# Two-branch attention layer with exponential smoothing, layer norms and feed-forward nets

A Trainium2 kernel in raw Bass, and a series of changes to it. Each change is traced through the code, then its result is given.

For each of four batches the kernel normalises `xn`, transposes and projects it, splits queries and keys into three bf16 parts, and stacks those parts through DRAM into `k_st` and `q_st` for score matmuls. Attention runs per branch, head group and query chunk: TensorE makes scores in three PSUM slots, ScalarE applies the exponential, TensorE accumulates into `o_bank`, and VectorE divides by the sum. Two feed-forward nets, the result and its normalisation follow chunk by chunk, while GpSimd and Sync issue the DMAs. Every order between engines, and between two VectorE instructions, is a counted semaphore wait; `Order` numbers uses of the four PSUM slots outside the scores and the nets, and `Steps` counts VectorE steps across loops. A first level subtracts a sampled maximum, and an "all" level reruns everything with the full maximum when a softmax sum exceeds a limit.

## The inputs

The reference program's inputs, by name, type and shape:

~~~text
L0_attn_x: float32 [4, 2048, 256]
L0_attn_wq1: float32 [128, 128]
L0_attn_bq1: float32 [128]
L0_attn_wk1: float32 [128, 128]
L0_attn_bk1: float32 [128]
L0_attn_wv1: float32 [128, 128]
L0_attn_bv1: float32 [128]
L0_attn_wo1: float32 [128, 128]
L0_attn_bo1: float32 [128]
L0_attn_wq2: float32 [128, 128]
L0_attn_bq2: float32 [128]
L0_attn_wk2: float32 [128, 128]
L0_attn_bk2: float32 [128]
L0_attn_wv2: float32 [128, 128]
L0_attn_bv2: float32 [128]
L0_attn_wo2: float32 [128, 128]
L0_attn_bo2: float32 [128]
L0_attn_g1: float32 [128]
L0_attn_be1: float32 [128]
L0_attn_g2: float32 [128]
L0_attn_be2: float32 [128]
L0_attn_w_ff1: float32 [1024, 256]
L0_attn_b_ff1: float32 [1024]
L0_attn_w_ff2: float32 [256, 1024]
L0_attn_b_ff2: float32 [256]
L0_attn_g_ff: float32 [256]
L0_attn_be_ff: float32 [256]
L0_ffn_W1: float32 [256, 1024]
L0_ffn_b1: float32 [1024]
L0_ffn_W2: float32 [1024, 256]
L0_ffn_b2: float32 [256]
~~~

## The kernel

This version passes the check below. Parts that the changes do not touch are left out, as marked.

~~~python
import numpy as np
import concourse.bass as bass
from concourse import mybir
from contextlib import ExitStack, contextmanager
from types import SimpleNamespace
B, S, D = 4, 2048, 256
DH = D // 2
HEADS, DK = 8, 16
FF = 1024
EPS = 1e-5
ALPHA, BETA = 0.1, 0.1
P = 128
TILES = S // P
CHUNK = 512
CHUNKS = S // CHUNK
CT = CHUNK // P
GROUPS = 2
GH = HEADS // GROUPS
ROW = P // GH
HB = FF // P
SLOT = 1024
SUM_LIMIT = 1e30
K_PART = [0, 1, 0, 2, 0, 1]
Q_PART = [0, 0, 1, 0, 2, 1]
STACK = DK * len(K_PART)
ROWS = STACK + 2
_WIDTHS = [("wqk", 4 * P), ("bqk", 4), ("wv", 2 * HEADS * ROW), ("bv", 2 * HEADS * ROW), ("wo", 2 * GROUPS * P),
           ("bo", 2 * DH), ("gamma", D), ("beta", D), ("gamma_ff", D), ("beta_ff", D), ("b_ff2", D), ("b2", D),
           ("b_ff1", HB), ("b1", HB), ("ident", P), ("holt", CHUNK), ("holt_state", 2 * CT), ("carry", CHUNK),
           ("carry_state", 2), ("own", HEADS)]
COLS, _at = {}, 0
for _name, _w in _WIDTHS:
    COLS[_name] = (_at, _at + _w)
    _at += _w
N_COLS = _at
SAMPLE = 32
MAX_USES = {"sample": TILES * HEADS * SAMPLE // SLOT, "all": HEADS * TILES * 2}
UNITS = GROUPS * CHUNKS
STEPS = 2 * TILES
LOADS = len(K_PART) * 2 + 2
class Steps:
    def __init__(self, eng, sem):
        self.eng, self.sem, self.base, self.n = eng, sem, 0, 0
    def __call__(self, instruction):
        self.n += 1
        return instruction.then_inc(self.sem, 1)
    def settle(self, wait=None):
        (wait or self.eng.wait_ge)(*(() if wait is None else (self.eng,)), self.sem, self.base + self.n)
    @contextmanager
    def over(self, times, per):
        base, n = self.base, self.n
        with self.eng.Fori(0, times) as i:
            self.base = base + i * per
            yield i
            assert self.n == n + per, (self.n - n, per)
        self.base, self.n = base, n + times * per
class Order:
    def __init__(self, mode):
        self.n = 0
        self.turn = self.take(4)
        self.branch = []
        for a in range(2):
            k = self.take(2)
            state = self.take(1) if a == 0 else None
            holt = self.take(2) if a == 0 else None
            self.branch.append(dict(k=k, state=state, holt=holt, v=self.take(4), q=self.take(2),
                                    max=self.take(MAX_USES[mode]), turn=self.take(1)))
        self.resid = self.take(2)
        self.out = [self.take(2), self.take(2)]
        self.uses = self.n
    def take(self, k):
        self.n += k
        return self.n - k
def build(nc, x, packed, w_ff, w_ffn, out, modes=("sample", "all")):
    f32, bf16, i32 = mybir.dt.float32, mybir.dt.bfloat16, mybir.dt.int32
    ALU, ACT, AX = mybir.AluOpType, mybir.ActivationFunctionType, mybir.AxisListType
    ds = bass.ds
    ctx = ExitStack()
    with ctx:
        def sb(name, shape, dt=f32):
            return ctx.enter_context(nc.sbuf_tensor(name, shape, dt))
        def dram(name, shape, dt):
            return nc.dram_tensor(name, shape, dt, kind="Internal").ap()
# ... lines 84 to 86 left out
        xt = sb("xt", [P, 2, S])
        xt_hi = sb("xt_hi", [P, S])
        att = xt
        v_sb = sb("v_sb", [P, 2, TILES, HEADS, ROW])
        p_sb = sb("p_sb", [P, 4, SLOT])
        k_st = sb("k_st", [P, HEADS, S], bf16)
        q_st = sb("q_st", [P, HEADS, S], bf16)
        scratch = sb("scratch", [P, SLOT])
        k_diag = sb("k_diag", [P, 2, HEADS, SAMPLE], bf16)
        negmax = sb("negmax", [P, HEADS, TILES])
        halfmax = sb("halfmax", [P, P, 2])
        negmax_t = sb("negmax_t", [P, 2, P], bf16)
        state = sb("state", [2, CHUNKS, DH])
        stats = sb("stats", [P, TILES, 6])
        mv = sb("mv", [P, TILES, 2])
        rs = sb("rs", [P, 3, TILES])
        sums = sb("sums", [P, B * 2 * UNITS])
        top = sb("top", [P, 1])
        top_row = sb("top_row", [1, P])
        again = sb("again", [1, 1], i32)
        part_dram = dram("part_dram", (2, 2, 3, P, S), bf16)
        m_dram = dram("m_dram", (2, 2, HEADS, S), bf16)
        ones_dram = dram("ones_dram", (2, GH, S), bf16)
        ffn_dram = dram("ffn_dram", (B, P, TILES, D), f32)
        def c(name):
            return con[:, COLS[name][0]:COLS[name][1]]
        wqk = c("wqk").rearrange("p (i n) -> p i n", i=4)
        bqk = c("bqk")
        wv = c("wv").rearrange("p (a n) -> p a n", a=2)
        bv = c("bv").rearrange("p (a n) -> p a n", a=2)
        wo = c("wo").rearrange("p (a g n) -> p a g n", a=2, g=GROUPS)
        bo = c("bo").rearrange("p (a n) -> p a n", a=2)
        ident = c("ident")
        holt = c("holt")
        holt_state = c("holt_state").rearrange("p (j i) -> p j i", i=2)
        carry = c("carry")[0:2, :]
        carry_state = c("carry_state")[0:2, :]
        def rows(name, k):
            lo, hi = COLS[name]
            return con[:, lo:hi].rearrange("p (k n) -> p k n", k=1).broadcast_to([P, k, hi - lo])
# ... lines 127 to 134 left out
        def chunk(i):
            return tail[:, i * SLOT:(i + 1) * SLOT].rearrange("p (t n) -> p t n", t=CT)
# ... lines 137 to 139 left out
        def net(flat):
            return (flat[:, 0:2 * FF].rearrange("p (k n) -> p k n", k=2),
                    flat[:, 2 * FF:4 * FF].rearrange("p (m n) -> p m n", m=HB))
        slot = [ctx.enter_context(nc.psum_tensor(f"slot{i}", [P, SLOT], f32)) for i in range(4)]
        o_bank = [slot[3][:, i * CHUNK:(i + 1) * CHUNK] for i in range(2)]
        def sem(name):
            return ctx.enter_context(nc.semaphore(name))
        consts_in = sem("consts_in")
        ones_made = sem("ones_made")
        ones_out = sem("ones_out")
        added = sem("added")
        checked = sem("checked")
        flagged = sem("flagged")
        held = sem("held")
        def semaphores(level):
            def new(name):
                return sem(f"{name}_{level}")
            return SimpleNamespace(
                x_in=new("x_in"),
                xn_ready=new("xn_ready"),
                xn_used=new("xn_used"),
                work_made=new("work_made"),
                work_read=new("work_read"),
                state_saved=new("state_saved"),
                state_made=new("state_made"),
                first_part=new("first_part"),
                parts_ready=new("parts_ready"),
                k_out=new("k_out"),
                q_out=new("q_out"),
                diag_ready=new("diag_ready"),
                all_ready=new("all_ready"),
                negmax_ready=new("negmax_ready"),
                negmax_parts=new("negmax_parts"),
                m_out=new("m_out"),
                stack_in=[new(f"stack_in_{g}") for g in range(GROUPS)],
                scores_made=new("scores_made"),
                exp_done=new("exp_done"),
                pv_done=new("pv_done"),
                o_read=new("o_read"),
                nets_in=new("nets_in"),
                hid_made=new("hid_made"),
                hid_read=new("hid_read"),
                net_done=new("net_done"),
                second_in=new("second_in"),
                second_ready=new("second_ready"),
                second_out=new("second_out"),
                y_ready=new("y_ready"),
                yt_made=new("yt_made"),
                yt_saved=new("yt_saved"),
                ff_read=new("ff_read"),
                back_in=new("back_in"),
                o_ready=new("o_ready"),
                stored=new("stored"),
                step=new("dve_steps"),
            )
        def hold(eng, semaphore, value):
            eng.wait_ge(semaphore, value)
            eng.sem_inc(held, 1)
        def batches(eng, prologue, middle, last):
            prologue(0)
            with eng.Fori(0, B - 1) as b:
                middle(b)
            last(B - 1)
        def net_number(b, cc, which):
            if isinstance(b, int) and b == -1:
                return cc
            if isinstance(b, int) and b == B - 1:
                return CHUNKS + 2 * CHUNKS * b + cc
            return CHUNKS + 2 * CHUNKS * b + 2 * cc + (1 - which)
        x_v = x.rearrange("b (t p) d -> b p t d", p=P)
        out_v = out.rearrange("b (t p) d -> b p t d", p=P)
        def one(dram_v, b, cc):
            return dram_v[ds(b, 1), :, ds(cc * CT, CT), :].rearrange("b p t d -> p (b t) d")
        block = ctx.enter_context(nc.Block())
        levels = [(mode, Order(mode), semaphores(n)) for n, mode in enumerate(modes)]
        def run(program, eng):
            program(eng, *levels[0])
            if len(levels) > 1:
                eng.wait_ge(flagged, 1)
                flag = eng.value_load(again[0:1, 0:1], min_val=0, max_val=1)
                with eng.If(flag > 0):
                    program(eng, *levels[1])
        def sync_program(sp, mode, order, s):
            def load_x(b):
                for i in range(CHUNKS):
                    sp.dma_start(xn[:, i * CT:(i + 1) * CT, :], one(x_v, b, i)).then_inc(s.x_in, 16)
            def load_net(dst, src):
                sp.dma_start(dst, src).then_inc(s.nets_in, 16)
            def prologue(b):
                for a in range(2):
                    br = 2 * b + a
                    for which, (parts, out) in enumerate(((k_parts, s.k_out), (q_parts, s.q_out))):
                        hold(sp, s.parts_ready, 4 * br + 2 * which + 2)
                        sp.dma_start(part_dram[a, which].rearrange("i p s -> p i s"), parts).then_inc(out, 16)
                    hold(sp, s.negmax_parts, br + 1)
                    sp.dma_start(m_dram[a].rearrange("i h (t n) -> (h t) i n", t=TILES), negmax_t[:, :, :]).then_inc(s.m_out, 16)
            def results(b, cc):
                n = CHUNKS * b + cc
                hold(sp, s.o_ready, n + 1)
                sp.dma_start(x4, one(ffn_dram, b, cc)).then_inc(s.back_in, 16)
                hold(sp, s.o_ready, n + 2)
                sp.dma_start(one(out_v, b, cc), o4).then_inc(s.stored, 16)
            def attended(b):
                hold(sp, s.pv_done, 2 * UNITS * TILES * (b + 1) + 2)
            def middle(b):
                hold(sp, s.xn_used, b + 1)
                load_x(b + 1)
                attended(b)
                load_net(w_ffn_sb, w_ffn)
                load_net(w_ff_sb, w_ff)
                prologue(b + 1)
                hold(sp, s.second_out, 16 * CHUNKS * (b + 1))
                with sp.Fori(0, CHUNKS) as cc:
                    results(b, cc)
            def last(b):
                attended(b)
                load_net(w_ff_sb, w_ff)
                with sp.Fori(0, CHUNKS) as cc:
                    results(b, cc)
# ... lines 259 to 261 left out
            batches(sp, prologue, middle, last)
            sp.wait_ge(s.second_out, 16 * CHUNKS * B)
            sp.wait_ge(s.stored, 16 * (CHUNKS * B + 1))
        @block.sync
        def _(sp):
            sp.dma_start(con[:, :], packed).then_inc(consts_in, 16)
            sp.wait_ge(ones_made, 1)
            sp.dma_start(ones_dram, q_st[0:2, 0:GH, :]).then_inc(ones_out, 16)
            run(sync_program, sp)
        def pool_program(pool, mode, order, s):
            def second_net(b, cc):
                n = CHUNKS * b + cc
                hold(pool, s.second_out, 16 * n)
                pool.dma_start(second, one(x_v, b, cc)).then_inc(s.second_in, 16)
                hold(pool, s.second_ready, n + 2)
                pool.dma_start(one(ffn_dram, b, cc), second).then_inc(s.second_out, 16)
            def fill(b, a, g):
                heads = slice(GH * g, GH * (g + 1))
                for which, (stack, parts) in enumerate(((k_st, K_PART), (q_st, Q_PART))):
                    for r, part in enumerate(parts):
                        src = part_dram[a, which, part, DK * GH * g:DK * GH * (g + 1), :].rearrange("(h d) s -> d h s", d=DK)
                        pool.dma_start(stack[DK * r:DK * (r + 1), heads, :], src).then_inc(s.stack_in[g], 16)
                pool.dma_start(k_st[STACK:ROWS, heads, :], ones_dram).then_inc(s.stack_in[g], 16)
                pool.dma_start(q_st[STACK:ROWS, heads, :], m_dram[a, :, heads, :]).then_inc(s.stack_in[g], 16)
            def first_fill(b):
                hold(pool, s.k_out, 16 * 2 * (b + 1) + 16)
                hold(pool, s.q_out, 16 * 2 * (b + 1) + 16)
                hold(pool, s.m_out, 32 * (b + 1))
                hold(pool, s.second_out, 16 * CHUNKS * (b + 1))
                fill(b, 0, 0)
            def prologue(b):
                with pool.Fori(0, CHUNKS) as cc:
                    second_net(b, cc)
                first_fill(b)
                fill(b, 0, 1)
                residual(b)
            def residual(b):
                hold(pool, s.work_made, b * order.uses + order.branch[0]["holt"] + 2)
                pool.wait_ge(s.y_ready, CHUNKS * b + 1)
                pool.tensor_tensor(resid[:, :, 0:DH], xn[:, :, 0:DH], bo[:, 0:1, :].broadcast_to([P, TILES, DH]), ALU.add)\
                    .then_inc(s.xn_used, 1)
            def refill(b):
                for g in range(GROUPS):
                    hold(pool, s.pv_done, TILES * (2 * UNITS * b + CHUNKS * (g + 1)) + 2)
                    fill(b, 1, g)
            def middle(b):
                refill(b)
                hold(pool, s.pv_done, TILES * (2 * UNITS * b + UNITS + CHUNKS) + 2)
                with pool.Fori(0, CHUNKS) as cc:
                    second_net(b + 1, cc)
                first_fill(b + 1)
                residual(b + 1)
                hold(pool, s.stored, 16 * (CHUNKS * (b + 1) + 1))
                fill(b + 1, 0, 1)
            def last(b):
                refill(b)
            batches(pool, prologue, middle, last)
        @block.gpsimd
        def _(pool):
            pool.memset(q_st[0:2, 0:GH, :], 1.0).then_inc(ones_made, 1)
            pool.wait_ge(consts_in, 16)
            pool.wait_ge(ones_out, 16)
            run(pool_program, pool)
        def scalar_program(act, mode, order, s):
            def prologue(b):
                for a in range(2):
                    br = 2 * b + a
                    at = order.branch[a]
                    for which, (parts, first) in enumerate(((k_parts, at["k"]), (q_parts, at["q"]))):
                        act.wait_ge(s.q_out if which else s.k_out, 16 * (br + 1))
                        if which == 1 and a == 1:
                            act.wait_ge(s.work_made, b * order.uses + order.branch[0]["turn"])
                        for i in range(2):
                            act.wait_ge(s.work_made, b * order.uses + first + i + 1)
                            act.activation(parts[:, 0, i * SLOT:(i + 1) * SLOT], slot[(first + i) % 4][:, :], ACT.Identity,
                                           bias=bqk[:, 2 * a + which:2 * a + which + 1]).then_inc(s.first_part, 1)
            def activate(b, cc, which):
                n = net_number(b, cc, which)
                act.wait_ge(s.net_done, n + 1)
                bias = c("b1") if which else c("b_ff1")
                for m in range(HB):
                    act.wait_ge(s.hid_made, HB * n + m + 1)
                    act.activation(hidden[:, m, :], slot[m // 2 % 2][:, (m % 2) * CHUNK:(m % 2 + 1) * CHUNK], ACT.Relu,
                                   bias=bias[:, m:m + 1]).then_inc(s.hid_read, 1)
            def attention(b):
                for half in range(2 * GROUPS):
                    with act.Fori(0, CHUNKS // 2) as pair:
                        for i in range(2):
                            u = 2 * UNITS * b + CHUNKS * half + 2 * pair + i
                            for n in range(STEPS):
                                act.wait_ge(s.scores_made, STEPS * u + n + 1)
                                if n % 2 == 0:
                                    act.wait_ge(s.pv_done, TILES * u + n // 2 + 1)
                                act.activation(p_sb[:, n % 4, :], slot[n % 3][:, :], ACT.Exp, scale=0.25).then_inc(s.exp_done, 1)
            def first(b):
                prologue(b)
                hold(act, s.k_out, 16 * 2 * (b + 1) + 16)
                with act.Fori(0, CHUNKS) as cc:
                    activate(-1, cc, 1)
            def middle(b):
                attention(b)
                prologue(b + 1)
                hold(act, s.k_out, 16 * 2 * (b + 2) + 16)
                with act.Fori(0, CHUNKS) as cc:
                    activate(b, cc, 1)
                    activate(b, cc, 0)
            def last(b):
                attention(b)
                with act.Fori(0, CHUNKS) as cc:
                    activate(b, cc, 0)
# ... lines 372 to 377 left out
        def _(act):
            act.wait_ge(consts_in, 16)
            run(scalar_program, act)
        NEWTON = 4
        RSQRT_STEPS = 3 + 3 * NEWTON
        def vector_program(dve, mode, order, s):
# ... lines 384 to 410 left out
            def norm_steps(n):
                return 3 * n + RSQRT_STEPS
            def layer_norm(b):
                dve.wait_ge(s.x_in, 16 * CHUNKS * (b + 1))
                tiles = [xn[:, t, :] for t in range(TILES)]
                normalise(tiles, tiles)
                dve.memset(state[:, :, :], 0.0).then_inc(s.xn_ready, 1)
                dve.wait_ge(s.xn_ready, b + 1)
                dve.tensor_copy(state[0:1, 0, :], xn[0:1, 0, 0:DH]).then_inc(s.state_saved, 1)
            def prologue(b):
                w0 = b * order.uses
                def made(j):
                    dve.wait_ge(s.work_made, w0 + j + 1)
                for j in range(4):
                    made(j)
                    dst = (xt[:, 0, :] if j < 2 else xt_hi[:, :])[:, (j % 2) * SLOT:(j % 2 + 1) * SLOT]
                    dve.tensor_copy(dst, slot[j][:, :]).then_inc(s.work_read, 1)
                dve.wait_ge(s.o_read, 2 * UNITS * b + 2)
                for a in range(2):
                    br = 2 * b + a
                    at = order.branch[a]
                    def split(which, parts, first):
                        for i in range(2):
                            lo, hi = i * SLOT, (i + 1) * SLOT
                            dve.wait_ge(s.first_part, 4 * br + 2 * which + i + 1)
                            dve.scalar_tensor_tensor(scratch[:, :], slot[(first + i) % 4][:, :], bqk[:, 2 * a + which:2 * a + which + 1],
                                                     parts[:, 0, lo:hi], ALU.add, ALU.subtract).then_inc(s.work_read, 1)
                            dve.wait_ge(s.work_read, w0 + first + i + 1 + 4)
                            step(dve.tensor_copy(parts[:, 1, lo:hi], scratch[:, :]))
                            step.settle()
                            dve.tensor_tensor(parts[:, 2, lo:hi], scratch[:, :], parts[:, 1, lo:hi], ALU.subtract).then_inc(s.parts_ready, 1)
                            dve.wait_ge(s.parts_ready, 4 * br + 2 * which + i + 1)
# ... lines 443 to 449 left out
                    if at["holt"] is not None:
# ... lines 451 to 455 left out
                        for i in range(2):
                            made(at["holt"] + i)
                            dve.tensor_copy(xt[:, 1, i * SLOT:(i + 1) * SLOT], slot[(at["holt"] + i) % 4][:, :]).then_inc(s.work_read, 1)
                    for i in range(4):
                        made(at["v"] + i)
                        dve.tensor_tensor(v_sb[:, a, 4 * i:4 * (i + 1), :, :].rearrange("p t h n -> p t (h n)"),
                                          slot[(at["v"] + i) % 4][:, :].rearrange("p (t n) -> p t n", t=4),
                                          bv[:, a:a + 1, :].broadcast_to([P, 4, HEADS * ROW]), ALU.add).then_inc(s.work_read, 1)
                    split(1, q_parts, at["q"])
                    if mode == "sample":
                        for i in range(4):
                            made(at["max"] + i)
                            ins = dve.tensor_reduce(negmax[:, :, 4 * i:4 * (i + 1)].rearrange("p h t -> p t h"),
                                                    slot[(at["max"] + i) % 4][:, :].rearrange("p (t h k) -> p t h k", h=HEADS, k=SAMPLE),
                                                    AX.X, ALU.max, negate=True)
                            ins.then_inc(s.work_read, 1)
                    else:
                        for h in range(HEADS):
                            dve.wait_ge(s.work_made, w0 + at["max"] + 2 * TILES * h)
                            for i in range(2):
                                dve.tensor_scalar(k_all[:, i, :], k_parts[:, i, :], c("own")[:, h:h + 1], None, ALU.mult)\
                                    .then_inc(s.all_ready, 1)
                            with dve.Fori(0, TILES // 2) as pair:
                                for i in range(4):
                                    j = at["max"] + 2 * TILES * h + i
                                    dve.wait_ge(s.work_made, w0 + j + 4 * pair + 1)
                                    dve.reduce_max(halfmax[:, ds(2 * pair + (TILES * h + i // 2), 1), i % 2], slot[j % 4][:, :], AX.X)\
                                        .then_inc(s.work_read, 1)
                        dve.wait_ge(s.work_read, w0 + at["turn"] + 4)
                        dve.tensor_reduce(negmax[:, :, :].rearrange("p h t -> p (h t)"), halfmax[:, :, :], AX.X, ALU.max, negate=True)\
                            .then_inc(s.negmax_ready, 1)
                    made(at["turn"])
                    src = slot[at["turn"] % 4][:, 0:P]
                    if a == 1 or not isinstance(b, int):
                        dve.wait_ge(s.m_out, 16 * br)
                    step(dve.tensor_copy(negmax_t[:, 0, :], src))
                    step.settle()
                    dve.tensor_tensor(negmax_t[:, 1, :], src, negmax_t[:, 0, :], ALU.subtract).then_inc(s.negmax_parts, 1)
                    dve.wait_ge(s.negmax_parts, br + 1)
                    dve.sem_inc(s.work_read, 1)
            def residual(b):
                for i in range(2):
                    j = order.resid + i
                    dve.wait_ge(s.work_made, b * order.uses + j + 1)
                    dve.tensor_tensor(resid[:, 8 * i:8 * (i + 1), DH:D], slot[j % 4][:, :].rearrange("p (t n) -> p t n", t=8),
                                      bo[:, 1:2, :].broadcast_to([P, 8, DH]), ALU.add).then_inc(s.work_read, 1)
            PER_UNIT = 3
            def attention(b, next_norm):
                den, rden = scratch[:, 0:CHUNK], scratch[:, CHUNK:]
                for a in range(2):
                    for g in range(GROUPS):
                        with step.over(CHUNKS // 2, 2 * PER_UNIT) as pair:
                            for i in range(2):
                                u = 2 * UNITS * b + UNITS * a + CHUNKS * g + 2 * pair + i
                                hold(dve, s.pv_done, TILES * (u + 1) + 2)
                                step(dve.stream_shuffle(den, o_bank[i], [DK] * 32))
                                step.settle()
                                step(dve.reciprocal(rden, den))
                                step(dve.reduce_max(sums[:, ds(u, 1)], den, AX.X))
                                step.settle()
                                dve.tensor_tensor(att[:, g, ds((2 * pair + i) * CHUNK, CHUNK)], o_bank[i], rden, ALU.mult)\
                                    .then_inc(s.o_read, 1)
                                dve.wait_ge(s.o_read, u + 1 + 2)
                        if a == 0 and g == 0 and next_norm:
                            layer_norm(b + 1)
                    for i in range(2):
                        j = order.out[a] + i
                        if a == 0 and i == 0:
                            dve.wait_ge(s.xn_used, b + 1)
                        dve.wait_ge(s.work_made, b * order.uses + j + 1)
                        half = resid[:, 8 * i:8 * (i + 1), a * DH:(a + 1) * DH]
                        dve.tensor_tensor(half, slot[j % 4][:, :].rearrange("p (t n) -> p t n", t=8), half, ALU.add)\
                            .then_inc(s.work_read, 1)
                dve.wait_ge(s.work_read, (b + 1) * order.uses + 4)
            def second_net(b, n, number):
                dve.wait_ge(s.second_in, 16 * (n + 1))
                dve.wait_ge(s.net_done, number + 2)
                step(dve.tensor_tensor(second, slot[3][:, :].rearrange("p (t n) -> p t n", t=CT), second, ALU.add))
                step.settle()
                dve.tensor_tensor(second, second, rows("b2", CT), ALU.add).then_inc(s.second_ready, 1)
            def first_y(b, cc):
                n = CHUNKS * b + cc
                srcs = [resid[:, ds(cc * CT + t, 1), a * DH:(a + 1) * DH].rearrange("p t n -> p (t n)")
                        for t in range(CT) for a in range(2)]
                normalise(srcs, [y4[:, t, a * DH:(a + 1) * DH] for t in range(CT) for a in range(2)])
                step(dve.tensor_tensor(y4, y4, rows("gamma", CT), ALU.mult))
                step.settle()
                dve.tensor_tensor(y4, y4, rows("beta", CT), ALU.add).then_inc(s.y_ready, 1)
                dve.wait_ge(s.y_ready, n + 2)
            def finish(b, cc, number):
                n = CHUNKS * b + cc
                dve.wait_ge(s.stored, 16 * (n + 1))
                dve.wait_ge(s.net_done, number + 2)
                dve.tensor_tensor(o4, slot[2][:, :].rearrange("p (t n) -> p t n", t=CT), y4, ALU.add).then_inc(s.ff_read, 1)
                dve.wait_ge(s.ff_read, n + 2)
                step(dve.tensor_tensor(o4, o4, rows("b_ff2", CT), ALU.add))
                step.settle()
# ... lines 553 to 559 left out
            def transposed_y(n):
                dve.wait_ge(s.yt_made, n + 1)
                dve.tensor_copy(yt_sb, slot[2][:, :]).then_inc(s.yt_saved, 1)
            per_last = norm_steps(8) + 1 + 1 + norm_steps(4) + 1
            per_chunk = per_last + 1
            def first(b):
                layer_norm(b)
                prologue(b)
                with step.over(CHUNKS, 1) as cc:
                    second_net(b, CHUNKS * b + cc, net_number(-1, cc, 1))
                residual(b)
            def middle(b):
                attention(b, True)
                prologue(b + 1)
                with step.over(CHUNKS, per_chunk) as cc:
                    first_y(b, cc)
                    second_net(b + 1, CHUNKS * (b + 1) + cc, net_number(b, cc, 1))
                    transposed_y(CHUNKS * b + cc)
                    finish(b, cc, net_number(b, cc, 0))
                residual(b + 1)
            def last(b):
                attention(b, False)
                with step.over(CHUNKS, per_last) as cc:
                    first_y(b, cc)
                    transposed_y(CHUNKS * b + cc)
                    finish(b, cc, net_number(b, cc, 0))
            dve.sem_inc(s.work_read, 4)
            dve.sem_inc(s.o_read, 2)
            for semaphore in (s.second_ready, s.y_ready, s.ff_read, s.o_ready):
                dve.sem_inc(semaphore, 1)
            first(0)
            per_middle = (2 * GROUPS * (CHUNKS // 2) * 2 * PER_UNIT + norm_steps(16)) + (2 * 4 + 2) + CHUNKS * per_chunk
            with step.over(B - 1, per_middle) as b:
                middle(b)
            last(B - 1)
        @block.vector
        def _(dve):
            dve.wait_ge(consts_in, 16)
            dve.tensor_tensor(c("b2"), c("b2"), c("beta_ff"), ALU.add).then_inc(added, 1)
            dve.wait_ge(added, 1)
            if len(levels) > 1:
                def check():
                    s = levels[0][2]
                    dve.wait_ge(s.second_out, 16 * CHUNKS * B)
                    dve.wait_ge(s.stored, 16 * (CHUNKS * B + 1))
                    dve.reduce_max(top[:, :], sums[:, :], AX.X).then_inc(added, 1)
                    dve.wait_ge(checked, 1)
                    dve.reduce_max(top_row[:, 0:1], slot[0][0:1, 0:P], AX.X).then_inc(added, 1)
                    dve.wait_ge(added, 3)
                    dve.tensor_scalar(again[:, :], top_row[:, 0:1], SUM_LIMIT, None, ALU.is_gt).then_inc(flagged, 1)
                vector_program(dve, *levels[0])
                check()
                dve.wait_ge(flagged, 1)
                flag = dve.value_load(again[0:1, 0:1], min_val=0, max_val=1)
                with dve.If(flag > 0):
                    vector_program(dve, *levels[1])
            else:
                vector_program(dve, *levels[0])
        def tensor_program(pe, mode, order, s):
            def prologue(b):
                w0 = b * order.uses
                def free(j):
                    pe.wait_ge(s.work_read, w0 + j + 1)
                def transpose8(j, src):
                    for t in range(8):
                        mm = pe.transpose(slot[j % 4][:, t * P:(t + 1) * P], src(t), ident)
                    mm.then_inc(s.work_made, 1)
                pe.wait_ge(s.work_read, w0 + 4)
                pe.wait_ge(s.xn_ready, b + 1)
                for j in range(4):
                    transpose8(j, lambda t: xn[:, 8 * (j % 2) + t, (j // 2) * DH:(j // 2 + 1) * DH])
                for a in range(2):
                    br = 2 * b + a
                    at = order.branch[a]
                    def project(which, first):
                        for i in range(2):
                            free(first + i)
                            for k in range(2):
                                mm = pe.matmul(slot[(first + i) % 4][:, k * CHUNK:(k + 1) * CHUNK], wqk[:, 2 * a + which, :],
                                               xt[:, a, (2 * i + k) * CHUNK:(2 * i + k + 1) * CHUNK], start=True, stop=True)
                            mm.then_inc(s.work_made, 1)
                    pe.wait_ge(s.work_read, w0 + (2 if a == 0 else order.branch[0]["holt"] + 2) + 4)
                    project(0, at["k"])
                    if at["holt"] is not None:
                        pe.wait_ge(s.work_read, w0 + 4 + 4)
                        for k in range(CHUNKS):
                            j = at["holt"] + k // 2
# ... lines 647 to 685 left out
                    else:
# ... lines 687 to 699 left out
                        pe.wait_ge(s.negmax_ready, br + 1)
                    pe.wait_ge(s.work_read, w0 + at["turn"] + 4)
                    pe.transpose(slot[at["turn"] % 4][:, 0:P], negmax[:, :, :].rearrange("p h t -> p (h t)"), ident).then_inc(s.work_made, 1)
            def net_hidden(number, w1, src):
                for m in range(HB):
                    pe.wait_ge(s.hid_read, HB * number + m + 1)
                    for k in range(2):
                        mm = pe.matmul(slot[m // 2 % 2][:, (m % 2) * CHUNK:(m % 2 + 1) * CHUNK], w1[:, k, m * P:(m + 1) * P],
                                       src(k), start=(k == 0), stop=(k == 1))
                    mm.then_inc(s.hid_made, 1)
            def net_out(number, sl, w2):
                for t in range(CT):
                    for m in range(HB):
                        if t == 0:
                            pe.wait_ge(s.hid_read, HB * number + m + 1 + 4)
                        mm = pe.matmul(sl[:, t * D:(t + 1) * D], hidden[:, m, t * P:(t + 1) * P], w2[:, m, :],
                                       start=(m == 0), stop=(m == HB - 1))
                mm.then_inc(s.net_done, 1)
            def second_net(b, cc, number):
                w1, w2 = net(w_ffn_sb)
                net_hidden(number, w1, lambda k: (xt[:, 0, :] if k == 0 else xt_hi[:, :])[:, ds(cc * CHUNK, CHUNK)])
                pe.wait_ge(s.second_ready, CHUNKS * b + cc + 1)
                net_out(number, slot[3], w2)
            def first_net(b, cc, number):
                n = CHUNKS * b + cc
                w1, w2 = net(w_ff_sb)
                pe.wait_ge(s.y_ready, n + 2)
                pe.wait_ge(s.ff_read, n + 1)
                for k in range(2):
                    for t in range(CT):
                        mm = pe.transpose(slot[2][:, k * CHUNK + t * P:k * CHUNK + (t + 1) * P], y4[:, t, k * P:(k + 1) * P], ident)
                mm.then_inc(s.yt_made, 1)
                pe.wait_ge(s.yt_saved, n + 1)
                net_hidden(number, w1, lambda k: yt2[:, k, :])
                net_out(number, slot[2], w2)
            def residual(b):
                pe.wait_ge(s.hid_read, HB * CHUNKS * (2 * b + 1) + 4)
                pe.wait_ge(s.y_ready, CHUNKS * b + 1)
                pe.wait_ge(s.ff_read, CHUNKS * b + 1)
                pe.wait_ge(s.second_ready, CHUNKS * (b + 1) + 1)
                for i in range(2):
                    j = order.resid + i
                    for t in range(8):
                        mm = pe.transpose(slot[j % 4][:, t * P:(t + 1) * P], xt[:, 1, (8 * i + t) * P:(8 * i + t + 1) * P], ident)
                    mm.then_inc(s.work_made, 1)
                pe.wait_ge(s.work_read, b * order.uses + order.resid + 2 + 4)
            def attention(b):
                w0 = b * order.uses
                for a in range(2):
                    for g in range(GROUPS):
                        hold(pe, s.stack_in[g], 16 * LOADS * (2 * b + a + 1))
                        with pe.Fori(0, CHUNKS // 2) as pair:
                            for i in range(2):
                                u = 2 * UNITS * b + UNITS * a + CHUNKS * g + 2 * pair + i
                                def scores(kt):
                                    for n in (2 * kt, 2 * kt + 1):
                                        pe.wait_ge(s.exp_done, STEPS * u + {0: -1, 1: 0, 2: 0}.get(n, n - 2) + 3)
                                        for k in range(2):
                                            h = GH * g + 2 * (n % 2) + k
                                            mm = pe.matmul(slot[n % 3][:, k * CHUNK:(k + 1) * CHUNK], k_st[0:ROWS, h, kt * P:(kt + 1) * P],
                                                           q_st[0:ROWS, h, ds((2 * pair + i) * CHUNK, CHUNK)], start=True, stop=True)
                                        mm.then_inc(s.scores_made, 1)
                                scores(0)
                                for kt in range(TILES):
                                    if kt + 1 < TILES:
                                        scores(kt + 1)
                                    if kt == 0:
                                        pe.wait_ge(s.o_read, u + 1)
                                    pe.wait_ge(s.exp_done, STEPS * u + 2 * kt + 2 + 3)
                                    for j in range(GH):
                                        n = 2 * kt + j // 2
                                        mm = pe.matmul(o_bank[i][ROW * j:ROW * (j + 1), :], v_sb[:, a, kt, GH * g + j, :],
                                                       p_sb[:, n % 4, (j % 2) * CHUNK:(j % 2 + 1) * CHUNK],
                                                       start=(kt == 0), stop=(kt == TILES - 1), skip_group_check=True)
                                    mm.then_inc(s.pv_done, 1)
                    pe.wait_ge(s.o_read, 2 * UNITS * b + UNITS * (a + 1) + 2)
                    for i in range(2):
                        j = order.out[a] + i
                        for t in range(8):
                            for g in range(GROUPS):
                                tok = 8 * i + t
                                mm = pe.matmul(slot[j % 4][:, t * P:(t + 1) * P], att[:, g, tok * P:(tok + 1) * P], wo[:, a, g, :],
                                               start=(g == 0), stop=(g == GROUPS - 1))
                        mm.then_inc(s.work_made, 1)
                    pe.wait_ge(s.work_read, w0 + order.out[a] + 2 + 4)
            def first(b):
                prologue(b)
                pe.wait_ge(s.work_read, b * order.uses + order.resid + 4)
                hold(pe, s.nets_in, 16)
                with pe.Fori(0, CHUNKS) as cc:
                    second_net(b, cc, net_number(-1, cc, 1))
                residual(b)
            def middle(b):
                attention(b)
                prologue(b + 1)
                pe.wait_ge(s.work_read, (b + 1) * order.uses + order.resid + 4)
                hold(pe, s.nets_in, 16 * (2 * b + 3))
                with pe.Fori(0, CHUNKS) as cc:
                    second_net(b + 1, cc, net_number(b, cc, 1))
                    first_net(b, cc, net_number(b, cc, 0))
                residual(b + 1)
            def last(b):
                attention(b)
                hold(pe, s.nets_in, 16 * 2 * B)
                with pe.Fori(0, CHUNKS) as cc:
                    first_net(b, cc, net_number(b, cc, 0))
            pe.sem_inc(s.pv_done, 2)
            pe.sem_inc(s.net_done, 1)
            batches(pe, first, middle, last)
        @block.tensor
        def _(pe):
            pe.wait_ge(consts_in, 16)
            tensor_program(pe, *levels[0])
            if len(levels) > 1:
                pe.wait_ge(added, 2)
                pe.transpose(slot[0][0:1, 0:P], top[:, :], ident).then_inc(checked, 1)
                pe.wait_ge(flagged, 1)
                flag = pe.value_load(again[0:1, 0:1], min_val=0, max_val=1)
                with pe.If(flag > 0):
                    tensor_program(pe, *levels[1])
def smoothing_tables():
    a = np.array([[1 - ALPHA, 1 - ALPHA], [-BETA * ALPHA, 1 - BETA * ALPHA]])
    cx = np.array([ALPHA, BETA * ALPHA])
    power = [np.eye(2)]
    for _ in range(CHUNK):
# ... lines 825 to 832 left out
def kernel(**inputs):
# ... lines 834 to 838 left out
    def put(name, a):
        lo, hi = COLS[name]
        packed[:a.shape[0], lo:hi] = a.reshape(a.shape[0], hi - lo)
    def by_partition(a):
        return np.broadcast_to(a.reshape(1, -1), (P, a.size))
# ... lines 844 to 869 left out
    def net(w1, w2):
        return np.concatenate([w1.reshape(2, P, FF).transpose(1, 0, 2).reshape(P, -1),
                               w2.reshape(HB, P, D).transpose(1, 0, 2).reshape(P, -1)], 1)
# ... lines 873 to 879 left out
    args = [nc.dram_tensor(k, a.shape, mybir.dt.from_np(a.dtype), kind="ExternalInput").ap() for k, a in arrays.items()]
    out = nc.dram_tensor("out", (B, S, D), mybir.dt.float32, kind="ExternalOutput").ap()
# ... lines 882 to 884 left out
~~~

## The check

Each version is built for the chip and then run in the instruction-level simulator with its race detector on. The run must end, and the outputs must be finite and agree with the reference within bounds. A version can fail by a data race (a PSUM bank conflict among them), a semaphore race, a deadlock, NaN or inf, wrong values, a read of memory that it has not written, or a refusal by the build. The simulator fills memory that was never written with NaN and refuses most reads of bytes that still belong to an earlier tile.

## Change 1, to the kernel above

~~~diff
--- before.py
+++ after.py
@@ -306,7 +306,6 @@
                     fill(b, 1, g)
             def middle(b):
                 refill(b)
-                hold(pool, s.pv_done, TILES * (2 * UNITS * b + UNITS + CHUNKS) + 2)
                 with pool.Fori(0, CHUNKS) as cc:
                     second_net(b + 1, cc)
                 first_fill(b + 1)
@@ -735,14 +734,14 @@
             def residual(b):
                 pe.wait_ge(s.hid_read, HB * CHUNKS * (2 * b + 1) + 4)
                 pe.wait_ge(s.y_ready, CHUNKS * b + 1)
-                pe.wait_ge(s.ff_read, CHUNKS * b + 1)
-                pe.wait_ge(s.second_ready, CHUNKS * (b + 1) + 1)
                 for i in range(2):
                     j = order.resid + i
                     for t in range(8):
                         mm = pe.transpose(slot[j % 4][:, t * P:(t + 1) * P], xt[:, 1, (8 * i + t) * P:(8 * i + t + 1) * P], ident)
                     mm.then_inc(s.work_made, 1)
                 pe.wait_ge(s.work_read, b * order.uses + order.resid + 2 + 4)
+                pe.wait_ge(s.ff_read, CHUNKS * b + 1)
+                pe.wait_ge(s.second_ready, CHUNKS * (b + 1) + 1)
             def attention(b):
                 w0 = b * order.uses
                 for a in range(2):
~~~

The change removes the pool's `hold` on `pv_done` before `second_net` in `middle`, and moves the tensor engine's waits on `ff_read` and `second_ready` in `residual` below its transposes. Two things are to be checked: whether the later holds keep `second` and the refilled stacks from being overwritten early, and whether `slot[2]` has been read by `finish` before `residual` transposes into it.

`refill` issues `fill(b, 1, 0)`, 14 loads into heads 0 to 3 of `k_st` and `q_st`, and then `fill(b, 1, 1)`. `first_fill` holds on `s.second_out` directly before `fill(b, 0, 0)`, so `second` shares bytes with group 0's stacks. For b = 0 the deleted hold asked `pv_done` for 16 * 12 + 2 = 194, which TensorE reaches only after `stack_in[0]` is at 448 and branch 1 has read group 0. What remains is `refill`'s 130, the end of branch 0, and `second_out` at 64, met by the prologue's stores. The later holds follow the load. The DMA page says that two DMAs on one queue are not ordered in their writes, so the load into `second` writes stack bytes that `fill(b, 1, 0)` may still be writing.

`order.resid` is 33, so `residual` writes slots 1 and 2. In `residual(1)` only `hid_read` and `y_ready` now precede the transposes, and `finish` may still be reading `slot[2]`. That second race comes after `attention(0)`, during which the Pool load is already issued.

Verdict: it fails with a data race.

Result: the version failed with a data race.

~~~text
RaceCondition: Single-core race (core 0)
WRITE(q_st) without proper synchronization with prior op WRITE(q_st) that updates stack_in_0_0 to 336, but this WRITE only waited on stack_in_0_0 >= 224. Both are SDMA packets (numbered per (queue, engine) ring, over the whole run, in the order their producers registered them): prior is packets on SWDGE queue 0 (qPoolDynamic) engines 0,1,2,3,4,5,6,7,8,9,10,11,12,13,14,15 (#42 on engine 0); current is packets on SWDGE queue 0 (qPoolDynamic) engines 0,1,2,3,4,5,6,7,8,9,10,11,12,13,14,15 (#64 on engine 0): the two DMAs spray these bytes over their engines differently (or the simulator does not kn [cut]
[cut]
~~~

## Change 2, to the kernel above

~~~diff
--- before.py
+++ after.py
@@ -526,7 +526,6 @@
                         half = resid[:, 8 * i:8 * (i + 1), a * DH:(a + 1) * DH]
                         dve.tensor_tensor(half, slot[j % 4][:, :].rearrange("p (t n) -> p t n", t=8), half, ALU.add)\
                             .then_inc(s.work_read, 1)
-                dve.wait_ge(s.work_read, (b + 1) * order.uses + 4)
             def second_net(b, n, number):
                 dve.wait_ge(s.second_in, 16 * (n + 1))
                 dve.wait_ge(s.net_done, number + 2)
@@ -743,6 +742,8 @@
                         mm = pe.transpose(slot[j % 4][:, t * P:(t + 1) * P], xt[:, 1, (8 * i + t) * P:(8 * i + t + 1) * P], ident)
                     mm.then_inc(s.work_made, 1)
                 pe.wait_ge(s.work_read, b * order.uses + order.resid + 2 + 4)
+                pe.wait_ge(s.ff_read, CHUNKS * b + 1)
+                pe.wait_ge(s.second_ready, CHUNKS * (b + 1) + 1)
             def attention(b):
                 w0 = b * order.uses
                 for a in range(2):
~~~

The change removes the vector engine's wait on `work_read` at the end of `attention`, and adds waits on `ff_read` and `second_ready` at the end of the tensor engine's `residual`. Two things are to be checked: whether the added waits can be met where `residual` reaches them, and whether the writes of `resid` in `attention` have completed before `first_y` reads it, in `last` too.

The two added lines ask `ff_read` for `CHUNKS * b + 1` and `second_ready` for `CHUNKS * (b + 1) + 1`. The same two waits, with the same values, still stand above the transposes in `residual`. Counts only rise, so both are already met when TensorE arrives.

The last writes of `resid` in `attention` are two `tensor_tensor` additions for `a = 1`, which raise `work_read`. In `middle`, `prologue(b + 1)` follows: TensorE waits for `work_read` at `w0 + 4` before its first transposes, and VectorE waits for those, so the additions are complete. In `last`, b = 3, `first_y` comes next. TensorE's own wait for 160 passes nothing back to VectorE first, and settles count only `step` instructions.

Chunk 0 passes tile 0's second half of `resid` to `normalise`, written by the `i = 0` addition, with no wait on that write. The VectorE page says its drain does not make a same-engine read-after-write safe. It measured that one intervening instruction removes the stale read, and the `i = 1` addition intervenes, so the rule broken is the detector's: a data race on `resid`.

Verdict: it fails with a data race.

Result: the version failed with a data race.

~~~text
RaceCondition: Single-core race (core 0)
READ(resid) without proper synchronization with prior op WRITE(resid) which is DVE instruction #1676, but this READ is only synchronized with DVE instructions through #1675.
Prior Instruction I-9137 : DVE TensorTensor wait:S[work_made_0]>=155 out=[dt.float32@resid_set+128:[[4096, 128], [256, 8], [1, 128]]] in=[dt.float32@slot1_set:[[1024, 128], [1, 1024]], dt.float32@resid_set+128:[[4096, 128], [256, 8], [1, 128]]] op=AluOpType.add  update:S[work_read_0]++1
Current Instruction I-9154 : DVE BNStats out=[dt.float32@stats_set+6:[[96, 128], [1, 6]]] in=[dt.float32@resid_set:R[DVE_tmp_9159][[4096, 128], [1, 128]]]  update:S[dve_steps_0]++1
~~~

## Change 3, to the kernel above

~~~diff
--- before.py
+++ after.py
@@ -171,7 +171,7 @@
                 negmax_ready=new("negmax_ready"),
                 negmax_parts=new("negmax_parts"),
                 m_out=new("m_out"),
-                stack_in=[new(f"stack_in_{g}") for g in range(GROUPS)],
+                stack_in=new("stack_in"),
                 scores_made=new("scores_made"),
                 exp_done=new("exp_done"),
                 pv_done=new("pv_done"),
@@ -280,9 +280,9 @@
                 for which, (stack, parts) in enumerate(((k_st, K_PART), (q_st, Q_PART))):
                     for r, part in enumerate(parts):
                         src = part_dram[a, which, part, DK * GH * g:DK * GH * (g + 1), :].rearrange("(h d) s -> d h s", d=DK)
-                        pool.dma_start(stack[DK * r:DK * (r + 1), heads, :], src).then_inc(s.stack_in[g], 16)
-                pool.dma_start(k_st[STACK:ROWS, heads, :], ones_dram).then_inc(s.stack_in[g], 16)
-                pool.dma_start(q_st[STACK:ROWS, heads, :], m_dram[a, :, heads, :]).then_inc(s.stack_in[g], 16)
+                        pool.dma_start(stack[DK * r:DK * (r + 1), heads, :], src).then_inc(s.stack_in, 16)
+                pool.dma_start(k_st[STACK:ROWS, heads, :], ones_dram).then_inc(s.stack_in, 16)
+                pool.dma_start(q_st[STACK:ROWS, heads, :], m_dram[a, :, heads, :]).then_inc(s.stack_in, 16)
             def first_fill(b):
                 hold(pool, s.k_out, 16 * 2 * (b + 1) + 16)
                 hold(pool, s.q_out, 16 * 2 * (b + 1) + 16)
@@ -526,7 +526,6 @@
                         half = resid[:, 8 * i:8 * (i + 1), a * DH:(a + 1) * DH]
                         dve.tensor_tensor(half, slot[j % 4][:, :].rearrange("p (t n) -> p t n", t=8), half, ALU.add)\
                             .then_inc(s.work_read, 1)
-                dve.wait_ge(s.work_read, (b + 1) * order.uses + 4)
             def second_net(b, n, number):
                 dve.wait_ge(s.second_in, 16 * (n + 1))
                 dve.wait_ge(s.net_done, number + 2)
@@ -735,19 +734,19 @@
             def residual(b):
                 pe.wait_ge(s.hid_read, HB * CHUNKS * (2 * b + 1) + 4)
                 pe.wait_ge(s.y_ready, CHUNKS * b + 1)
-                pe.wait_ge(s.ff_read, CHUNKS * b + 1)
-                pe.wait_ge(s.second_ready, CHUNKS * (b + 1) + 1)
                 for i in range(2):
                     j = order.resid + i
                     for t in range(8):
                         mm = pe.transpose(slot[j % 4][:, t * P:(t + 1) * P], xt[:, 1, (8 * i + t) * P:(8 * i + t + 1) * P], ident)
                     mm.then_inc(s.work_made, 1)
                 pe.wait_ge(s.work_read, b * order.uses + order.resid + 2 + 4)
+                pe.wait_ge(s.ff_read, CHUNKS * b + 1)
+                pe.wait_ge(s.second_ready, CHUNKS * (b + 1) + 1)
             def attention(b):
                 w0 = b * order.uses
                 for a in range(2):
                     for g in range(GROUPS):
-                        hold(pe, s.stack_in[g], 16 * LOADS * (2 * b + a + 1))
+                        hold(pe, s.stack_in, 16 * LOADS * (4 * b + 2 * a + g + 1))
                         with pe.Fori(0, CHUNKS // 2) as pair:
                             for i in range(2):
                                 u = 2 * UNITS * b + UNITS * a + CHUNKS * g + 2 * pair + i
~~~

The change merges both `stack_in` semaphores into one, drops the vector engine's `work_read` wait ending `attention`, and moves the `ff_read` and `second_ready` waits in `residual` below its transposes. Two things are to be checked: whether reaching a `stack_in` count proves that the group about to be read has landed, and whether `finish` has read `slot[2]` before `residual` writes it.

`prologue(0)` on Pool runs `first_fill` and then `fill(b, 0, 1)` with no wait between them, so 28 loads worth 448 are in flight on one `stack_in`. TensorE's first hold, for b = a = g = 0, asks for 16 * 14 = 224. The DMA page says that each of the 16 engines adds 1 when its own share lands, that different engines finish independently, and that two DMAs in flight on one semaphore can fill each other's count. Increments from group 1's loads therefore count toward 224 while loads of group 0 are still landing. The hold does not prove that `k_st` and `q_st` heads 0 to 3 are there: a semaphore race on `stack_in`, harmful on the chip as well.

`residual(1)` writes slots 33 % 4 = 1 and 34 % 4 = 2 after only `hid_read` and `y_ready`, so `finish` may still be reading `slot[2]`. In `last`, `first_y` also reads `resid` with no wait on its writes. Both come later: `residual(0)` precedes any use of `slot[2]` by `first_net`, and the next thing TensorE meets is the hold in `attention(0)`.

Verdict: it fails with a semaphore race.

Result: the version failed with a semaphore race.

~~~text
SemaphoreRace: PE (I-13790) waits for semaphore $123 stack_in_0 >= 224, which can be met by Pool (I-460) (incremented it to 16), Pool (I-461) (incremented it to 32), Pool (I-462) (incremented it to 48), Pool (I-463) (incremented it to 64), Pool (I-464) (incremented it to 80), Pool (I-465) (incremented it to 96), Pool (I-466) (incremented it to 112), Pool (I-467) (incremented it to 128), Pool (I-468) (incremented it to 144), Pool (I-469) (incremented it to 160), Pool (I-470) (incremented it to 176), Pool (I-471) (incremented it to 192), Pool (I-472) (incremented it to 208), Pool (I-473) (incremented it to 224) and also by Pool (I-472) (incremented it to 208), Pool (I-473) (incremented it to 224), Pool (I-474) (incremented it to 240), Pool (I-475) (incremented it to 256), Pool (I-476) (incremented it to 272), Pool (I-477) (incremented it to 288), Pool (I-478) (incremented it to 304), Pool (I-479) (incremented it to 320), Pool (I-480) (incremented it to 336), Pool (I-481) (incremented it to 352), Pool (I-482) (incremented it to 368), Pool (I-483) (incremented it to 384), Pool (I-484) (incremented it to 400), Pool (I-485) (incremented it to 416): on hardware the wait may pass after either.
~~~

## Change 4, to the kernel above

~~~diff
--- before.py
+++ after.py
@@ -271,7 +271,8 @@
         def pool_program(pool, mode, order, s):
             def second_net(b, cc):
                 n = CHUNKS * b + cc
-                hold(pool, s.second_out, 16 * n)
+                if not isinstance(n, int) or n > 0:
+                    hold(pool, s.second_out, 16 * n)
                 pool.dma_start(second, one(x_v, b, cc)).then_inc(s.second_in, 16)
                 hold(pool, s.second_ready, n + 2)
                 pool.dma_start(one(ffn_dram, b, cc), second).then_inc(s.second_out, 16)
@@ -290,7 +291,7 @@
                 hold(pool, s.second_out, 16 * CHUNKS * (b + 1))
                 fill(b, 0, 0)
             def prologue(b):
-                with pool.Fori(0, CHUNKS) as cc:
+                for cc in range(CHUNKS):
                     second_net(b, cc)
                 first_fill(b)
                 fill(b, 0, 1)
@@ -743,6 +744,8 @@
                         mm = pe.transpose(slot[j % 4][:, t * P:(t + 1) * P], xt[:, 1, (8 * i + t) * P:(8 * i + t + 1) * P], ident)
                     mm.then_inc(s.work_made, 1)
                 pe.wait_ge(s.work_read, b * order.uses + order.resid + 2 + 4)
+                pe.wait_ge(s.ff_read, CHUNKS * b + 1)
+                pe.wait_ge(s.second_ready, CHUNKS * (b + 1) + 1)
             def attention(b):
                 w0 = b * order.uses
                 for a in range(2):
~~~

The change unrolls the pool's `prologue` loop, skips the `hold` on `second_out` when `n` is the integer 0, and adds waits on `ff_read` and `second_ready` at the end of the tensor engine's `residual`. Two things are to be checked: whether the first load into `second` needs no wait on `second_out`, and whether the added waits can be met where `residual` reaches them.

In `prologue(0)` both `b` and `cc` are Python integers, so `n` is 0, 1, 2, 3. Only n = 0 skips the hold, whose value would be 0, and no store has yet left `second`. Before `run`, Pool waits for `ones_out` at 16, so the start-up memset and the DMA reading it are finished. Chunks 1 to 3 hold for 16, 32 and 48, the full count of each preceding store. In `middle`, `n` is built from the loop register and is not an `int`, so the hold stays. The "all" level starts after `flagged`, which follows `second_out` at 256.

The added waits repeat the values above the transposes. In `residual(0)` they are `ff_read` at 1, the seed that VectorE adds, and `second_ready` at 5, the seed and four chunks. In `residual(b + 1)`, the chunk loops of `finish` and `second_net` supply the counts. VectorE completes those loops before its own `residual`, whose `work_made` increments come from transposes standing above the added lines. No circle forms, and both waits are already met.

Verdict: it passes the check.

Result: the version passed the check.
